# A change to a kernel

A Trainium2 kernel in Tile for eight cores. Each change is traced through the code before it is run; then its result is given, and at the end why.

## The inputs

From the reference program:

~~~python
kernel_name = 'mk_xattn_ffn_d1_seqx_r8_200a4c'
~~~

The reference program's inputs, by name, type and shape, before any split over the cores:

~~~text
x: bfloat16 [4, 256, 128]
ctx_1024: bfloat16 [4, 256, 128]
L0_ffn_gate_w: bfloat16 [128, 8]
L0_ffn_gate_b: bfloat16 [8]
L0_ffn_w1: bfloat16 [8, 128, 512]
L0_ffn_w3: bfloat16 [8, 128, 512]
L0_ffn_w2: bfloat16 [8, 512, 128]
~~~

## The kernel

This version passes the check below.

~~~python
import concourse.bass as bass
import concourse.tile as tile
from concourse import mybir
BF = mybir.dt.bfloat16
F32 = mybir.dt.float32
U32 = mybir.dt.uint32
I32 = mybir.dt.int32
ACT = mybir.ActivationFunctionType
ALU = mybir.AluOpType
AX = mybir.AxisListType
ET = mybir.EngineType
PSUM = bass.MemoryType.PSUM
NEG = -1.0e30
EPS = 1e-5
SC = float(8 ** -0.5)
def input_shard_spec():
    return {
        "x": (("core_a", "core_b"), "hbm", None),
        "ctx_1024": (("core_a", "core_b"), None, None),
    }
def kernel(tc, ins, outs):
    nc = tc.nc
    x, ctx = ins["x"], ins["ctx_1024"]
    gw, gb = ins["L0_ffn_gate_w"], ins["L0_ffn_gate_b"]
    w1, w3, w2 = ins["L0_ffn_w1"], ins["L0_ffn_w3"], ins["L0_ffn_w2"]
    out = outs[0]
    V, S, G, T = nc.vector, nc.scalar, nc.gpsimd, nc.tensor
    with tc.tile_pool(name="const", bufs=1) as cp, tc.tile_pool(name="work", bufs=1) as wp, \
            tc.manual_schedule(engines={ET.PE, ET.Activation, ET.DVE, ET.Pool, ET.SP}):
        xt = cp.tile([128, 128], BF, name="xt")
        vt = cp.tile([128, 2, 128], BF, name="vt")
        gws = cp.tile([128, 8], BF, name="gws")
        gbs = cp.tile([1, 8], BF, name="gbs")
        w1s = cp.tile([128, 8, 512], BF, name="w1s")
        w3s = cp.tile([128, 8, 512], BF, name="w3s")
        w2s = cp.tile([128, 8, 4, 128], BF, name="w2s")
        nc.sync.dma_start(out=xt[:], in_=x[0])
        S.dma_start(out=vt[:], in_=ctx[0].rearrange("(j p) d -> p j d", p=128))
        S.preload_act_table_set("natural_log_exp_and_others")
        for e in range(0, 8, 4):
            nc.sync.dma_start(out=w1s[:, e:e + 4, :], in_=w1[e:e + 4].rearrange("e d f -> d e f"))
            nc.sync.dma_start(out=w3s[:, e:e + 4, :], in_=w3[e:e + 4].rearrange("e d f -> d e f"))
            nc.sync.dma_start(out=w2s[:, e:e + 4], in_=w2[e:e + 4].rearrange("e (p c) d -> p e c d", c=4))
            if e == 0:
                nc.sync.dma_start(out=gws[:], in_=gw[:, :])
                nc.sync.dma_start(out=gbs[:], in_=gb[:].unsqueeze(0))
        ones = cp.tile([128, 128], BF, name="ones")
        V.memset(ones[:], 1.0)
        vaug = cp.tile([128, 2, 16, 9], BF, name="vaug")
        V.memset(vaug[:], 1.0)
        epst = cp.tile([128, 1], F32, name="epst")
        V.memset(epst[:], EPS)
        pmh = cp.tile([128, 2], F32, name="pmh")
        V.memset(pmh[:, 0:1], 0.5)
        V.memset(pmh[:, 1:2], -0.5)
        ident = cp.tile([128, 128], BF, name="ident")
        G.memset(ident[:], 0.0)
        G.affine_select(out=ident[:], in_=ident[:], compare_op=ALU.not_equal, fill=1.0, base=0,
                        pattern=[[-1, 128]], channel_multiplier=1)
        M = cp.tile([128, 384], BF, name="M")
        G.iota(M[:], pattern=[[1, 384]], base=-128, channel_multiplier=-1, allow_small_or_imprecise_dtypes=True)
        G.affine_select(out=M[:], in_=M[:], compare_op=ALU.is_ge, fill=NEG, base=128,
                        pattern=[[-1, 384]], channel_multiplier=1)
        half = G.partition_id() % 2
        B0 = cp.tile([128, 256], BF, name="B0")
        G.tensor_copy(out=B0[:], in_=M[:, bass.ds(128 - half * 128, 256)])
        iota8 = cp.tile([128, 8], F32, name="iota8")
        G.iota(iota8[:], pattern=[[1, 8]], base=0, channel_multiplier=0, allow_small_or_imprecise_dtypes=True)
        hm = cp.tile([128, 4], F32, name="hm")
        V.tensor_reduce(out=hm[:], in_=ident[:].rearrange("p (g i e) -> p i g e", g=4, i=4), axis=AX.XY, op=ALU.add)
        msI = cp.tile([128, 16, 128], BF, name="msI")
        def mk_msI(h):
            V.tensor_scalar(out=msI[:, h, :], in0=ident[:], scalar1=float(2.0 ** (1 - h / 2.0)),
                            scalar2=None, op0=ALU.mult)
        for h in range(8):
            mk_msI(h)
        kTm = wp.tile([128, 4, 256], BF, name="kTm")
        qT = wp.tile([128, 128], BF, name="qT")
        PT = wp.tile([128, 4, 2, 4, 128], BF, name="PT")
        xn = wp.tile([128, 128], BF, name="xn")
        x2 = wp.tile([128, 128], F32, name="x2")
        st2 = wp.tile([128, 4, 6], F32, name="st2")
        rec = wp.tile([128, 16], F32, name="rec")
        at = wp.tile([128, 16, 8], F32, name="at")
        mv2 = wp.tile([128, 2], F32, name="mv2")
        rs2 = wp.tile([128, 2], F32, name="rs2")
        with tc.tile_pool(name="pss", bufs=6, space=PSUM) as ps, \
                tc.tile_pool(name="psm", bufs=2, space=PSUM) as pm:
            sc = {}
            def bias(g, j):
                t = ps.tile([128, 512], F32, name="sc")
                sc[(g, j)] = t
                T.matmul(t[:], lhsT=B0[:, 128 * j:128 * j + 128],
                         rhs=msI[:, 4 * g:4 * g + 4, :].rearrange("p h t -> p (h t)"),
                         start=True, stop=False, skip_group_check=True)
            def score(g, j):
                r = slice(32 * g, 32 * g + 32)
                t = sc[(g, j)]
                for i in range(4):
                    T.matmul(t[:, 128 * i:128 * i + 128], lhsT=kTm[r, i, 128 * j:128 * j + 128], rhs=qT[r, :],
                             start=False, stop=(i == 3), skip_group_check=True, tile_position=(32 * g, 0))
            def expo(g, j):
                S.activation(out=PT[:, g, j].rearrange("p h t -> p (h t)"), in_=sc[(g, j)][:], func=ACT.Exp, scale=SC)
            wup = pm.tile([128, 512], F32, name="sm")
            for k in range(10):
                T.matmul(wup[:, 0:128], lhsT=ones[:], rhs=ones[:], start=True, stop=True)
            st = wp.tile([128, 6], F32, name="st")
            mv = wp.tile([128, 2], F32, name="mv")
            rs = wp.tile([128, 2], F32, name="rs")
            V.bn_stats(out=st[:], in_=xt[:])
            V.bn_aggr(out=mv[:], in_=st[:])
            S.activation(out=rs[:, 0:1], in_=mv[:, 1:2], func=ACT.Ln, bias=epst[:])
            S.activation(out=rs[:, 1:2], in_=rs[:, 0:1], func=ACT.Exp, scale=-0.5)
            for g in range(2):
                for j in range(2):
                    bias(g, j)
            kp = pm.tile([128, 256], BF, name="sm")
            for j in range(2):
                T.transpose(kp[:, 128 * j:128 * j + 128], vt[:, j, :], ident[:])
            V.tensor_scalar(out=kTm[:, 0, :], in0=kp[:], scalar1=hm[:, 0:1], scalar2=None, op0=ALU.mult)
            V.tensor_scalar(out=xn[:], in0=xt[:], scalar1=mv[:, 0:1], scalar2=rs[:, 1:2], op0=ALU.subtract,
                            op1=ALU.mult)
            S.mul(kTm[:, 1, :], kp[:], hm[:, 1:2])
            qp = pm.tile([128, 128], BF, name="sm")
            T.transpose(qp[:], xn[:], ident[:])
            S.mul(kTm[:, 2, :], kp[:], hm[:, 2:3])
            V.tensor_scalar(out=kTm[:, 3, :], in0=kp[:], scalar1=hm[:, 3:4], scalar2=None, op0=ALU.mult)
            V.tensor_copy(out=qT[:], in_=qp[:])
            for h in range(8, 16):
                mk_msI(h)
            V.tensor_copy(out=vaug[:, :, :, 0:8], in_=vt[:].rearrange("p j (h e) -> p j h e", e=8))
            for g in range(2):
                for j in range(2):
                    score(g, j)
            for j in range(2):
                bias(2, j)
            for j in range(2):
                score(2, j)
            for g in range(4):
                for j in range(2):
                    expo(g, j)
                if g == 0:
                    for j in range(2):
                        bias(3, j)
                        score(3, j)
                ao = pm.tile([128, 4, 9], F32, name="sm")
                for i in range(4):
                    for j in range(2):
                        T.matmul(ao[:, i, :], lhsT=PT[:, g, j, i, :], rhs=vaug[:, j, 4 * g + i, :], start=(j == 0),
                                 stop=(j == 1))
                hs, cs = slice(4 * g, 4 * g + 4), slice(32 * g, 32 * g + 32)
                V.reciprocal(out=rec[:, hs], in_=ao[:, :, 8])
                V.tensor_tensor(out=at[:, hs, :], in0=ao[:, :, 0:8],
                                in1=rec[:, hs].unsqueeze(2).broadcast_to([128, 4, 8]), op=ALU.mult)
                V.tensor_tensor(out=x2[:, cs], in0=at[:, hs, :].rearrange("p h e -> p (h e)"), in1=xt[:, cs], op=ALU.add)
                V.bn_stats(out=st2[:, g, :], in_=x2[:, cs])
        xn2 = wp.tile([128, 128], BF, name="xn2")
        xT2 = wp.tile([128, 128], BF, name="xT2")
        cw = wp.tile([128, 8], F32, name="cw")
        y = wp.tile([128, 128], BF, name="y")
        V.bn_aggr(out=mv2[:], in_=st2[:].rearrange("p g s -> p (g s)"))
        S.activation(out=rs2[:, 0:1], in_=mv2[:, 1:2], func=ACT.Ln, bias=epst[:])
        S.activation(out=rs2[:, 1:2], in_=rs2[:, 0:1], func=ACT.Exp, scale=-0.5)
        S.preload_act_table(ACT.Silu)
        V.tensor_scalar(out=xn2[:], in0=x2[:], scalar1=mv2[:, 0:1], scalar2=rs2[:, 1:2], op0=ALU.subtract, op1=ALU.mult)
        with tc.tile_pool(name="pf1", bufs=1, space=PSUM) as pf1, \
                tc.tile_pool(name="pfo", bufs=2, space=PSUM) as pfo, \
                tc.tile_pool(name="pfh", bufs=2, space=PSUM) as pfh, \
                tc.tile_pool(name="hh", bufs=3) as hp:
            wu2 = pfo.tile([128, 512], F32, name="fo")
            for k in range(18):
                T.matmul(wu2[:, 0:128], lhsT=ones[:], rhs=ones[:], start=True, stop=True)
            tp = pf1.tile([128, 128], BF, name="misc")
            T.transpose(tp[:], xn2[:], ident[:])
            V.tensor_copy(out=xT2[:], in_=tp[:])
            h1, h3, sl, hh, fo, fs = {}, {}, {}, {}, {}, {}
            def mm1(e):
                h1[e] = pfh.tile([128, 4, 128], F32, name="h1")
                we = w1s[:, e, :].rearrange("p (f c) -> p c f", c=4)
                for c in range(4):
                    T.matmul(h1[e][:, c, :], lhsT=we[:, c, :], rhs=xT2[:], start=True, stop=True)
            def mm3(e):
                h3[e] = pfh.tile([128, 4, 128], F32, name="h3")
                we = w3s[:, e, :].rearrange("p (f c) -> p c f", c=4)
                for c in range(4):
                    T.matmul(h3[e][:, c, :], lhsT=we[:, c, :], rhs=xT2[:], start=True, stop=True)
            def silu(e):
                sl[e] = hp.tile([128, 4, 128], BF, name="sl")
                S.activation(out=sl[e][:], in_=h1[e][:], func=ACT.Silu)
            def mul(e):
                hh[e] = hp.tile([128, 4, 128], BF, name="hh")
                V.tensor_tensor(out=hh[e][:], in0=sl[e][:], in1=h3[e][:], op=ALU.mult)
            def mm2(e):
                fo[e] = pfo.tile([128, 128], F32, name="fo")
                for c in range(4):
                    T.matmul(fo[e][:], lhsT=hh[e][:, c, :], rhs=w2s[:, e, c, :], start=(c == 0), stop=(c == 3))
            def scale(e):
                fs[e] = hp.tile([128, 128], BF, name="fs")
                S.mul(fs[e][:], fo[e][:], cw[:, e:e + 1])
            acc = pf1.tile([128, 128], F32, name="acc")
            def accum(e):
                T.matmul(acc[:], lhsT=ident[:], rhs=fs[e][:], start=(e == 0), stop=(e == 7))
            mm1(0)
            lg = pf1.tile([128, 8], F32, name="misc")
            T.matmul(lg[:], lhsT=xT2[:], rhs=gws[:], start=True, stop=False)
            T.matmul(lg[:], lhsT=ones[0:1, :], rhs=gbs[:], start=False, stop=True)
            mm1(1)
            mm3(0)
            mm3(1)
            silu(0)
            silu(1)
            mx = wp.tile([128, 8], F32, name="mx")
            lgs = wp.tile([128, 8], F32, name="lgs")
            ix = wp.tile([128, 8], U32, name="ix")
            dd = wp.tile([128, 1], F32, name="dd")
            th = wp.tile([128, 1], F32, name="th")
            ww = wp.tile([128, 2], F32, name="ww")
            ixf = wp.tile([128, 2], F32, name="ixf")
            c0 = wp.tile([128, 8], F32, name="c0")
            V.tensor_copy(out=lgs[:], in_=lg[:])
            V.max_with_indices(mx[:], ix[:], lgs[:])
            V.tensor_tensor(out=dd[:], in0=mx[:, 0:1], in1=mx[:, 1:2], op=ALU.subtract)
            V.tensor_copy(out=ixf[:], in_=ix[:, 0:2])
            S.activation(out=th[:], in_=dd[:], func=ACT.Tanh, scale=0.5)
            mul(0)
            V.tensor_scalar(out=ww[:], in0=pmh[:], scalar1=th[:], scalar2=0.5, op0=ALU.mult, op1=ALU.add)
            V.tensor_scalar(out=c0[:], in0=iota8[:], scalar1=ixf[:, 0:1], scalar2=ww[:, 0:1],
                            op0=ALU.is_equal, op1=ALU.mult)
            V.tensor_scalar(out=cw[:], in0=iota8[:], scalar1=ixf[:, 1:2], scalar2=ww[:, 1:2],
                            op0=ALU.is_equal, op1=ALU.mult)
            V.tensor_tensor(out=cw[:], in0=cw[:], in1=c0[:], op=ALU.add)
            for e in range(8):
                if e + 2 < 8:
                    mm1(e + 2)
                    mm3(e + 2)
                    silu(e + 2)
                if e + 1 < 8:
                    mul(e + 1)
                mm2(e)
                scale(e)
                if e > 0:
                    accum(e - 1)
            accum(7)
            V.tensor_tensor(out=y[:], in0=acc[:], in1=x2[:], op=ALU.add)
        every = wp.tile([128, 8, 128], BF, name="every")
        with tc.collective(replica_groups=[list(range(8))], shared_outs=[every[:]], sems=1) as cc:
            (recv,) = cc.sems
            cc.remote_dma_broadcast_einops(every[:], y[:], remote_sem=recv, repeat="R (a j) f -> S (R a) j f",
                                           sizes={"j": 8})
            cc.wait_inc(recv, 16, acquire=[every[:]])
        nc.sync.dma_start(out=out[:, :, :].flatten().rearrange("(p f) -> p f", p=128),
                          in_=every[:].rearrange("p j f -> p (j f)"))
~~~

## The check

Each version is built for the chip and then run in the instruction-level simulator with its race detector on. The run must end, and the outputs must be finite and agree with the reference within bounds. A version can fail by a data race, a semaphore race, a deadlock, NaN or inf, wrong values, a read of memory that it has not written, or a refusal by the build. The simulator fills memory that was never written with NaN and refuses most reads of bytes that still belong to an earlier tile. Tile gives a tile its slot at its first write; tiles of one tag take their slots in the order in which the code first writes them, while other ready work may be reordered; a deadlock over slots is found when the kernel is built.

## Change 1, to the kernel above

~~~diff
--- before.py
+++ after.py
@@ -13,10 +13,11 @@
 NEG = -1.0e30
 EPS = 1e-5
 SC = float(8 ** -0.5)
+KLIM = 350.0
 def input_shard_spec():
     return {
-        "x": (("core_a", "core_b"), "hbm", None),
-        "ctx_1024": (("core_a", "core_b"), None, None),
+        "x": (("core_b", "hbm"), None, None),
+        "ctx_1024": (("core_b", "hbm"), None, None),
     }
 def kernel(tc, ins, outs):
     nc = tc.nc
@@ -26,15 +27,17 @@
     out = outs[0]
     V, S, G, T = nc.vector, nc.scalar, nc.gpsimd, nc.tensor
     with tc.tile_pool(name="const", bufs=1) as cp, tc.tile_pool(name="work", bufs=1) as wp, \
+            tc.tile_pool(name="ps", bufs=1, space=PSUM) as ps, tc.tile_pool(name="hh", bufs=3) as hp, \
             tc.manual_schedule(engines={ET.PE, ET.Activation, ET.DVE, ET.Pool, ET.SP}):
-        xt = cp.tile([128, 128], BF, name="xt")
+        xab = cp.tile([128, 2, 128], BF, name="xab")
         vt = cp.tile([128, 2, 128], BF, name="vt")
         gws = cp.tile([128, 8], BF, name="gws")
         gbs = cp.tile([1, 8], BF, name="gbs")
         w1s = cp.tile([128, 8, 512], BF, name="w1s")
         w3s = cp.tile([128, 8, 512], BF, name="w3s")
         w2s = cp.tile([128, 8, 4, 128], BF, name="w2s")
-        nc.sync.dma_start(out=xt[:], in_=x[0])
+        for u in range(2):
+            nc.sync.dma_start(out=xab[64 * u:64 * u + 64], in_=x[0, 128 * u:128 * u + 128].rearrange("(s p) d -> p s d", s=2))
         S.dma_start(out=vt[:], in_=ctx[0].rearrange("(j p) d -> p j d", p=128))
         S.preload_act_table_set("natural_log_exp_and_others")
         for e in range(0, 8, 4):
@@ -44,39 +47,47 @@
             if e == 0:
                 nc.sync.dma_start(out=gws[:], in_=gw[:, :])
                 nc.sync.dma_start(out=gbs[:], in_=gb[:].unsqueeze(0))
-        ones = cp.tile([128, 128], BF, name="ones")
+        ones = cp.tile([128, 256], BF, name="ones")
         V.memset(ones[:], 1.0)
-        vaug = cp.tile([128, 2, 16, 9], BF, name="vaug")
-        V.memset(vaug[:], 1.0)
         epst = cp.tile([128, 1], F32, name="epst")
         V.memset(epst[:], EPS)
-        pmh = cp.tile([128, 2], F32, name="pmh")
-        V.memset(pmh[:, 0:1], 0.5)
-        V.memset(pmh[:, 1:2], -0.5)
+        half = V.partition_id() // 4
         ident = cp.tile([128, 128], BF, name="ident")
         G.memset(ident[:], 0.0)
         G.affine_select(out=ident[:], in_=ident[:], compare_op=ALU.not_equal, fill=1.0, base=0,
                         pattern=[[-1, 128]], channel_multiplier=1)
-        M = cp.tile([128, 384], BF, name="M")
-        G.iota(M[:], pattern=[[1, 384]], base=-128, channel_multiplier=-1, allow_small_or_imprecise_dtypes=True)
-        G.affine_select(out=M[:], in_=M[:], compare_op=ALU.is_ge, fill=NEG, base=128,
-                        pattern=[[-1, 384]], channel_multiplier=1)
-        half = G.partition_id() % 2
-        B0 = cp.tile([128, 256], BF, name="B0")
-        G.tensor_copy(out=B0[:], in_=M[:, bass.ds(128 - half * 128, 256)])
-        iota8 = cp.tile([128, 8], F32, name="iota8")
-        G.iota(iota8[:], pattern=[[1, 8]], base=0, channel_multiplier=0, allow_small_or_imprecise_dtypes=True)
-        hm = cp.tile([128, 4], F32, name="hm")
-        V.tensor_reduce(out=hm[:], in_=ident[:].rearrange("p (g i e) -> p i g e", g=4, i=4), axis=AX.XY, op=ALU.add)
+        M = cp.tile([128, 320], BF, name="M")
+        G.iota(M[:], pattern=[[1, 320]], base=-64, channel_multiplier=-1, allow_small_or_imprecise_dtypes=True)
+        u64 = cp.tile([128, 1], F32, name="u64")
+        G.memset(u64[0:64, :], 0.0)
+        G.memset(u64[64:128, :], 64.0)
+        vaug = cp.tile([128, 2, 16, 9], BF, name="vaug")
+        G.memset(vaug[:, :, :, 8:9], 1.0)
+        PT1 = wp.tile([128, 16, 128], BF, name="PT1")
+        G.memset(PT1[:, :, 0:64], 0.0)
         msI = cp.tile([128, 16, 128], BF, name="msI")
         def mk_msI(h):
-            V.tensor_scalar(out=msI[:, h, :], in0=ident[:], scalar1=float(2.0 ** (1 - h / 2.0)),
-                            scalar2=None, op0=ALU.mult)
-        for h in range(8):
-            mk_msI(h)
+            c = float(2.0 ** (1 - h / 2.0))
+            if h < 10:
+                V.tensor_scalar(out=msI[:, h, :], in0=ident[:], scalar1=c, scalar2=None, op0=ALU.mult)
+            else:
+                S.mul(msI[:, h, :], ident[:], c)
+        for h in range(16):
+            if h != 8 and h != 9:
+                mk_msI(h)
+        B0 = cp.tile([128, 256], BF, name="B0")
+        mk = cp.tile([128, 256], BF, name="mk")
+        V.tensor_scalar(out=mk[:], in0=M[:, bass.ds(64 - half * 64, 256)], scalar1=u64[:], scalar2=NEG, op0=ALU.is_gt,
+                        op1=ALU.mult)
+        V.scalar_tensor_tensor(out=B0[:], in0=M[:, bass.ds(64 - half * 64, 256)], scalar=u64[:], in1=mk[:],
+                               op0=ALU.subtract, op1=ALU.add)
+        mk_msI(8)
+        mk_msI(9)
+        xt = wp.tile([128, 128], BF, name="xt")
+        hm = cp.tile([128, 4], F32, name="hm")
         kTm = wp.tile([128, 4, 256], BF, name="kTm")
         qT = wp.tile([128, 128], BF, name="qT")
-        PT = wp.tile([128, 4, 2, 4, 128], BF, name="PT")
+        PT0 = wp.tile([128, 16, 128], BF, name="PT0")
         xn = wp.tile([128, 128], BF, name="xn")
         x2 = wp.tile([128, 128], F32, name="x2")
         st2 = wp.tile([128, 4, 6], F32, name="st2")
@@ -84,169 +95,254 @@
         at = wp.tile([128, 16, 8], F32, name="at")
         mv2 = wp.tile([128, 2], F32, name="mv2")
         rs2 = wp.tile([128, 2], F32, name="rs2")
-        with tc.tile_pool(name="pss", bufs=6, space=PSUM) as ps, \
-                tc.tile_pool(name="psm", bufs=2, space=PSUM) as pm:
-            sc = {}
-            def bias(g, j):
-                t = ps.tile([128, 512], F32, name="sc")
-                sc[(g, j)] = t
-                T.matmul(t[:], lhsT=B0[:, 128 * j:128 * j + 128],
-                         rhs=msI[:, 4 * g:4 * g + 4, :].rearrange("p h t -> p (h t)"),
-                         start=True, stop=False, skip_group_check=True)
-            def score(g, j):
+        ksq = wp.tile([128, 32, 8], F32, name="ksq")
+        ksm = wp.tile([128, 32], F32, name="ksm")
+        kmx = wp.tile([128, 1], F32, name="kmx")
+        vio = wp.tile([128, 1], BF, name="vio")
+        flg = wp.tile([1, 1], I32, name="flg")
+        bk = [ps.tile([128, 512], F32, name=f"bk{k}") for k in range(8)]
+        trb, aob = bk[6], bk[7]
+        ao_all = aob[:, 0:144].rearrange("p (h e) -> p h e", e=9)
+        def flat(ap):
+            return ap.rearrange("p h t -> p (h t)")
+        def bias0(g):
+            T.matmul(bk[g][:], lhsT=B0[:, 0:128], rhs=flat(msI[:, 4 * g:4 * g + 4, :]), start=True, stop=False,
+                     skip_group_check=True)
+        def late(g):
+            return bk[4 + g // 2][:, 256 * (g % 2):256 * (g % 2) + 256]
+        def bias1(g, n):
+            o = bk[4 + g // 2][:, 256 * (g % 2):256 * (g % 2) + 256 * n]
+            T.matmul(o.rearrange("p (h t) -> p h t", t=64), lhsT=B0[:, 128:256], rhs=msI[:, 4 * g:4 * g + 4 * n, 64:128],
+                     start=True, stop=False, skip_group_check=True)
+        def score0(gs, stop=True):
+            for i in range(4):
+                for g in gs:
+                    r = slice(32 * g, 32 * g + 32)
+                    T.matmul(bk[g][:, 128 * i:128 * i + 128], lhsT=kTm[r, i, 0:128], rhs=qT[r, :], start=False,
+                             stop=(stop and i == 3), skip_group_check=True, tile_position=(32 * g, 0))
+        def score1(gs, stop=True):
+            for i in range(4):
+                for g in gs:
+                    r = slice(32 * g, 32 * g + 32)
+                    T.matmul(late(g)[:, 64 * i:64 * i + 64], lhsT=kTm[r, i, 128:256], rhs=qT[r, 64:128], start=False,
+                             stop=(stop and i == 3), skip_group_check=True, tile_position=(32 * g, 0))
+        def exp0(g):
+            S.activation(out=flat(PT0[:, 4 * g:4 * g + 4, :]), in_=bk[g][:], func=ACT.Exp, scale=SC)
+        def exp1(g, n):
+            o = bk[4 + g // 2][:, 256 * (g % 2):256 * (g % 2) + 256 * n]
+            S.activation(out=PT1[:, 4 * g:4 * g + 4 * n, 64:128], in_=o.rearrange("p (h t) -> p h t", t=64), func=ACT.Exp,
+                         scale=SC)
+        def av(g):
+            for h in range(4 * g, 4 * g + 4):
+                T.matmul(ao_all[:, h, :], lhsT=PT0[:, h, :], rhs=vaug[:, 0, h, :], start=True, stop=False)
+                T.matmul(ao_all[:, h, :], lhsT=PT1[:, h, :], rhs=vaug[:, 1, h, :], start=False, stop=True)
+        def finish(g):
+            hs, cs = slice(4 * g, 4 * g + 4), slice(32 * g, 32 * g + 32)
+            ao = ao_all[:, hs, :]
+            V.reciprocal(out=rec[:, hs], in_=ao[:, :, 8])
+            V.tensor_tensor(out=at[:, hs, :], in0=ao[:, :, 0:8],
+                            in1=rec[:, hs].unsqueeze(2).broadcast_to([128, 4, 8]), op=ALU.mult)
+            V.tensor_tensor(out=x2[:, cs], in0=flat(at[:, hs, :]), in1=xt[:, cs], op=ALU.add)
+            V.bn_stats(out=st2[:, g, :], in_=x2[:, cs])
+        def warm(n):
+            for _ in range(n):
+                T.matmul(aob[:, 256:512], lhsT=ones[:, 0:128], rhs=ones[:], start=True, stop=True)
+        warm(4)
+        st = wp.tile([128, 6], F32, name="st")
+        mv = wp.tile([128, 2], F32, name="mv")
+        rs = wp.tile([128, 2], F32, name="rs")
+        xsel = xab[:].rearrange("p s d -> p (s d)")[:, bass.ds(half * 128, 128)]
+        V.tensor_reduce(out=hm[:], in_=ident[:].rearrange("p (g i e) -> p i g e", g=4, i=4), axis=AX.XY, op=ALU.add)
+        V.bn_stats(out=st[:], in_=xsel)
+        V.tensor_copy(out=xt[:], in_=xsel)
+        V.bn_aggr(out=mv[:], in_=st[:])
+        S.activation(out=rs[:, 0:1], in_=mv[:, 1:2], func=ACT.Ln, bias=epst[:])
+        S.activation(out=rs[:, 1:2], in_=rs[:, 0:1], func=ACT.Exp, scale=-0.5)
+        G.tensor_tensor(out=flat(ksq[:]), in0=flat(vt[:]), in1=flat(vt[:]), op=ALU.mult)
+        G.tensor_copy(out=vaug[:, :, :, 0:8], in_=vt[:].rearrange("p j (h e) -> p j h e", e=8))
+        kp = trb[:, 0:128].bitcast(BF)
+        qp = trb[:, 128:192].bitcast(BF)
+        vp = trb[0:1, 256:257]
+        bias0(0)
+        bias1(0, 2)
+        bias0(1)
+        for j in range(2):
+            T.transpose(kp[:, 128 * j:128 * j + 128], vt[:, j, :], ident[:])
+        bias0(2)
+        V.tensor_scalar(out=kTm[:, 0, :], in0=kp, scalar1=hm[:, 0:1], scalar2=None, op0=ALU.mult)
+        V.tensor_scalar(out=xn[:], in0=xt[:], scalar1=mv[:, 0:1], scalar2=rs[:, 1:2], op0=ALU.subtract,
+                        op1=ALU.mult)
+        V.tensor_scalar(out=kTm[:, 1, :], in0=kp, scalar1=hm[:, 1:2], scalar2=None, op0=ALU.mult)
+        S.mul(kTm[:, 2, :], kp, hm[:, 2:3])
+        S.mul(kTm[:, 3, :], kp, hm[:, 3:4])
+        T.transpose(qp, xn[:], ident[:])
+        bias0(3)
+        V.tensor_copy(out=qT[:], in_=qp)
+        V.tensor_reduce(out=ksm[:], in_=ksq[:], axis=AX.X, op=ALU.add)
+        V.tensor_reduce(out=kmx[:], in_=ksm[:], axis=AX.X, op=ALU.max)
+        V.tensor_scalar(out=vio[:], in0=kmx[:], scalar1=KLIM, scalar2=None, op0=ALU.is_gt)
+        score0((0, 1, 2, 3))
+        score1((0, 1))
+        bias1(2, 2)
+        score1((2, 3))
+        warm(2)
+        T.matmul(vp, lhsT=vio[:], rhs=ones[:, 0:1], start=True, stop=True)
+        V.tensor_copy(out=flg[:], in_=vp)
+        exp0(0)
+        exp1(0, 2)
+        exp0(1)
+        exp0(2)
+        exp1(2, 1)
+        av(0)
+        finish(0)
+        warm(3)
+        av(1)
+        finish(1)
+        warm(3)
+        unsafe = nc.values_load(flg[:], engines=[ET.PE, ET.Activation, ET.DVE], min_val=0, max_val=128)
+        exp0(3)
+        exp1(3, 1)
+        av(2)
+        finish(2)
+        av(3)
+        finish(3)
+        with tc.If(unsafe > 0):
+            nmx = wp.tile([128, 16], F32, name="nmx")
+            DG = wp.tile([128, 4, 128], BF, name="DG")
+            s1 = trb[:].rearrange("p (k s) -> p k s", k=2)
+            for g in range(4):
                 r = slice(32 * g, 32 * g + 32)
-                t = sc[(g, j)]
+                for u in range(2):
+                    c = 4 * g + 2 * u
+                    for k in range(2):
+                        T.matmul(s1[:, k, :], lhsT=msI[:, c + k, :], rhs=B0[:], start=(k == 0), stop=False,
+                                 skip_group_check=True)
+                    for k in range(2):
+                        T.matmul(s1[:, k, :], lhsT=qT[r, :], rhs=kTm[r, 2 * u + k, :], start=False, stop=(k == 1),
+                                 skip_group_check=True, tile_position=(32 * g, 0))
+                    V.tensor_reduce(out=nmx[:, c:c + 2], in_=s1, axis=AX.X, op=ALU.max, negate=True)
                 for i in range(4):
-                    T.matmul(t[:, 128 * i:128 * i + 128], lhsT=kTm[r, i, 128 * j:128 * j + 128], rhs=qT[r, :],
-                             start=False, stop=(i == 3), skip_group_check=True, tile_position=(32 * g, 0))
-            def expo(g, j):
-                S.activation(out=PT[:, g, j].rearrange("p h t -> p (h t)"), in_=sc[(g, j)][:], func=ACT.Exp, scale=SC)
-            wup = pm.tile([128, 512], F32, name="sm")
-            for k in range(10):
-                T.matmul(wup[:, 0:128], lhsT=ones[:], rhs=ones[:], start=True, stop=True)
-            st = wp.tile([128, 6], F32, name="st")
-            mv = wp.tile([128, 2], F32, name="mv")
-            rs = wp.tile([128, 2], F32, name="rs")
-            V.bn_stats(out=st[:], in_=xt[:])
-            V.bn_aggr(out=mv[:], in_=st[:])
-            S.activation(out=rs[:, 0:1], in_=mv[:, 1:2], func=ACT.Ln, bias=epst[:])
-            S.activation(out=rs[:, 1:2], in_=rs[:, 0:1], func=ACT.Exp, scale=-0.5)
-            for g in range(2):
-                for j in range(2):
-                    bias(g, j)
-            kp = pm.tile([128, 256], BF, name="sm")
-            for j in range(2):
-                T.transpose(kp[:, 128 * j:128 * j + 128], vt[:, j, :], ident[:])
-            V.tensor_scalar(out=kTm[:, 0, :], in0=kp[:], scalar1=hm[:, 0:1], scalar2=None, op0=ALU.mult)
-            V.tensor_scalar(out=xn[:], in0=xt[:], scalar1=mv[:, 0:1], scalar2=rs[:, 1:2], op0=ALU.subtract,
-                            op1=ALU.mult)
-            S.mul(kTm[:, 1, :], kp[:], hm[:, 1:2])
-            qp = pm.tile([128, 128], BF, name="sm")
-            T.transpose(qp[:], xn[:], ident[:])
-            S.mul(kTm[:, 2, :], kp[:], hm[:, 2:3])
-            V.tensor_scalar(out=kTm[:, 3, :], in0=kp[:], scalar1=hm[:, 3:4], scalar2=None, op0=ALU.mult)
-            V.tensor_copy(out=qT[:], in_=qp[:])
-            for h in range(8, 16):
-                mk_msI(h)
-            V.tensor_copy(out=vaug[:, :, :, 0:8], in_=vt[:].rearrange("p j (h e) -> p j h e", e=8))
-            for g in range(2):
-                for j in range(2):
-                    score(g, j)
-            for j in range(2):
-                bias(2, j)
-            for j in range(2):
-                score(2, j)
-            for g in range(4):
-                for j in range(2):
-                    expo(g, j)
-                if g == 0:
-                    for j in range(2):
-                        bias(3, j)
-                        score(3, j)
-                ao = pm.tile([128, 4, 9], F32, name="sm")
-                for i in range(4):
-                    for j in range(2):
-                        T.matmul(ao[:, i, :], lhsT=PT[:, g, j, i, :], rhs=vaug[:, j, 4 * g + i, :], start=(j == 0),
-                                 stop=(j == 1))
-                hs, cs = slice(4 * g, 4 * g + 4), slice(32 * g, 32 * g + 32)
-                V.reciprocal(out=rec[:, hs], in_=ao[:, :, 8])
-                V.tensor_tensor(out=at[:, hs, :], in0=ao[:, :, 0:8],
-                                in1=rec[:, hs].unsqueeze(2).broadcast_to([128, 4, 8]), op=ALU.mult)
-                V.tensor_tensor(out=x2[:, cs], in0=at[:, hs, :].rearrange("p h e -> p (h e)"), in1=xt[:, cs], op=ALU.add)
-                V.bn_stats(out=st2[:, g, :], in_=x2[:, cs])
+                    V.tensor_scalar(out=DG[:, i, :], in0=ident[:], scalar1=nmx[:, 4 * g + i:4 * g + i + 1],
+                                    scalar2=None, op0=ALU.mult)
+                bias0(g)
+                score0((g,), stop=False)
+                T.matmul(bk[g][:], lhsT=ones[:, 0:128], rhs=flat(DG[:]), start=False, stop=True, skip_group_check=True)
+                exp0(g)
+                bias1(g, 1)
+                score1((g,), stop=False)
+                T.matmul(late(g).rearrange("p (h t) -> p h t", t=64), lhsT=ones[:, 0:128], rhs=DG[:, :, 64:128],
+                         start=False, stop=True, skip_group_check=True)
+                exp1(g, 1)
+                av(g)
+                finish(g)
+        iota8 = cp.tile([128, 8], F32, name="iota8")
+        G.iota(iota8[:], pattern=[[1, 8]], base=0, channel_multiplier=0, allow_small_or_imprecise_dtypes=True)
+        pmh = cp.tile([128, 2], F32, name="pmh")
+        G.memset(pmh[:, 0:1], 0.5)
+        G.memset(pmh[:, 1:2], -0.5)
         xn2 = wp.tile([128, 128], BF, name="xn2")
         xT2 = wp.tile([128, 128], BF, name="xT2")
         cw = wp.tile([128, 8], F32, name="cw")
         y = wp.tile([128, 128], BF, name="y")
+        NP = 5
+        warm(6)
         V.bn_aggr(out=mv2[:], in_=st2[:].rearrange("p g s -> p (g s)"))
         S.activation(out=rs2[:, 0:1], in_=mv2[:, 1:2], func=ACT.Ln, bias=epst[:])
         S.activation(out=rs2[:, 1:2], in_=rs2[:, 0:1], func=ACT.Exp, scale=-0.5)
         S.preload_act_table(ACT.Silu)
         V.tensor_scalar(out=xn2[:], in0=x2[:], scalar1=mv2[:, 0:1], scalar2=rs2[:, 1:2], op0=ALU.subtract, op1=ALU.mult)
-        with tc.tile_pool(name="pf1", bufs=1, space=PSUM) as pf1, \
-                tc.tile_pool(name="pfo", bufs=2, space=PSUM) as pfo, \
-                tc.tile_pool(name="pfh", bufs=2, space=PSUM) as pfh, \
-                tc.tile_pool(name="hh", bufs=3) as hp:
-            wu2 = pfo.tile([128, 512], F32, name="fo")
-            for k in range(18):
-                T.matmul(wu2[:, 0:128], lhsT=ones[:], rhs=ones[:], start=True, stop=True)
-            tp = pf1.tile([128, 128], BF, name="misc")
-            T.transpose(tp[:], xn2[:], ident[:])
-            V.tensor_copy(out=xT2[:], in_=tp[:])
-            h1, h3, sl, hh, fo, fs = {}, {}, {}, {}, {}, {}
-            def mm1(e):
-                h1[e] = pfh.tile([128, 4, 128], F32, name="h1")
-                we = w1s[:, e, :].rearrange("p (f c) -> p c f", c=4)
-                for c in range(4):
-                    T.matmul(h1[e][:, c, :], lhsT=we[:, c, :], rhs=xT2[:], start=True, stop=True)
-            def mm3(e):
-                h3[e] = pfh.tile([128, 4, 128], F32, name="h3")
-                we = w3s[:, e, :].rearrange("p (f c) -> p c f", c=4)
-                for c in range(4):
-                    T.matmul(h3[e][:, c, :], lhsT=we[:, c, :], rhs=xT2[:], start=True, stop=True)
-            def silu(e):
-                sl[e] = hp.tile([128, 4, 128], BF, name="sl")
-                S.activation(out=sl[e][:], in_=h1[e][:], func=ACT.Silu)
-            def mul(e):
-                hh[e] = hp.tile([128, 4, 128], BF, name="hh")
-                V.tensor_tensor(out=hh[e][:], in0=sl[e][:], in1=h3[e][:], op=ALU.mult)
-            def mm2(e):
-                fo[e] = pfo.tile([128, 128], F32, name="fo")
-                for c in range(4):
-                    T.matmul(fo[e][:], lhsT=hh[e][:, c, :], rhs=w2s[:, e, c, :], start=(c == 0), stop=(c == 3))
-            def scale(e):
-                fs[e] = hp.tile([128, 128], BF, name="fs")
-                S.mul(fs[e][:], fo[e][:], cw[:, e:e + 1])
-            acc = pf1.tile([128, 128], F32, name="acc")
-            def accum(e):
-                T.matmul(acc[:], lhsT=ident[:], rhs=fs[e][:], start=(e == 0), stop=(e == 7))
-            mm1(0)
-            lg = pf1.tile([128, 8], F32, name="misc")
-            T.matmul(lg[:], lhsT=xT2[:], rhs=gws[:], start=True, stop=False)
-            T.matmul(lg[:], lhsT=ones[0:1, :], rhs=gbs[:], start=False, stop=True)
-            mm1(1)
-            mm3(0)
-            mm3(1)
-            silu(0)
-            silu(1)
-            mx = wp.tile([128, 8], F32, name="mx")
-            lgs = wp.tile([128, 8], F32, name="lgs")
-            ix = wp.tile([128, 8], U32, name="ix")
-            dd = wp.tile([128, 1], F32, name="dd")
-            th = wp.tile([128, 1], F32, name="th")
-            ww = wp.tile([128, 2], F32, name="ww")
-            ixf = wp.tile([128, 2], F32, name="ixf")
-            c0 = wp.tile([128, 8], F32, name="c0")
-            V.tensor_copy(out=lgs[:], in_=lg[:])
-            V.max_with_indices(mx[:], ix[:], lgs[:])
-            V.tensor_tensor(out=dd[:], in0=mx[:, 0:1], in1=mx[:, 1:2], op=ALU.subtract)
-            V.tensor_copy(out=ixf[:], in_=ix[:, 0:2])
-            S.activation(out=th[:], in_=dd[:], func=ACT.Tanh, scale=0.5)
-            mul(0)
-            V.tensor_scalar(out=ww[:], in0=pmh[:], scalar1=th[:], scalar2=0.5, op0=ALU.mult, op1=ALU.add)
-            V.tensor_scalar(out=c0[:], in0=iota8[:], scalar1=ixf[:, 0:1], scalar2=ww[:, 0:1],
-                            op0=ALU.is_equal, op1=ALU.mult)
-            V.tensor_scalar(out=cw[:], in0=iota8[:], scalar1=ixf[:, 1:2], scalar2=ww[:, 1:2],
-                            op0=ALU.is_equal, op1=ALU.mult)
-            V.tensor_tensor(out=cw[:], in0=cw[:], in1=c0[:], op=ALU.add)
-            for e in range(8):
-                if e + 2 < 8:
-                    mm1(e + 2)
-                    mm3(e + 2)
-                    silu(e + 2)
-                if e + 1 < 8:
-                    mul(e + 1)
-                mm2(e)
+        tp = trb[:, 0:64].bitcast(BF)
+        T.transpose(tp, xn2[:], ident[:])
+        V.tensor_copy(out=xT2[:], in_=tp)
+        h1, h3, sl, hh, fo, fs = {}, {}, {}, {}, {}, {}
+        xs = wp.tile([128, 8, 128], BF, name="xs")
+        xsT = wp.tile([128, 8, 128], BF, name="xsT")
+        def mm1(e):
+            h1[e] = bk[e % 2][:].rearrange("p (c t) -> p c t", c=4)
+            we = w1s[:, e, :].rearrange("p (f c) -> p c f", c=4)
+            for c in range(4):
+                T.matmul(h1[e][:, c, :], lhsT=we[:, c, :], rhs=xT2[:], start=True, stop=True)
+        def mm3(e):
+            h3[e] = bk[2 + e % 2][:].rearrange("p (c t) -> p c t", c=4)
+            we = w3s[:, e, :].rearrange("p (f c) -> p c f", c=4)
+            rhs = xT2[:] if e < NP else xsT[:, e, :]
+            for c in range(4):
+                T.matmul(h3[e][:, c, :], lhsT=we[:, c, :], rhs=rhs, start=True, stop=True)
+        def silu(e):
+            sl[e] = hp.tile([128, 4, 128], BF, name="sl")
+            S.activation(out=sl[e][:], in_=h1[e], func=ACT.Silu)
+        def mul(e):
+            hh[e] = hp.tile([128, 4, 128], BF, name="hh")
+            V.tensor_tensor(out=hh[e][:], in0=sl[e][:], in1=h3[e], op=ALU.mult)
+        acc = aob[:, 0:128]
+        def mm2(e):
+            if e < NP:
+                fo[e] = bk[4 + e % 2][:, 0:128]
+            for c in range(4):
+                if e < NP:
+                    T.matmul(fo[e], lhsT=hh[e][:, c, :], rhs=w2s[:, e, c, :], start=(c == 0), stop=(c == 3))
+                else:
+                    T.matmul(acc, lhsT=hh[e][:, c, :], rhs=w2s[:, e, c, :], start=False,
+                             stop=(e == 7 and c == 3))
+        def scale(e):
+            fs[e] = hp.tile([128, 128], BF, name="fs")
+            S.mul(fs[e][:], fo[e], cw[:, e:e + 1])
+        def accum(e):
+            T.matmul(acc, lhsT=ident[:], rhs=fs[e][:], start=(e == 0), stop=False)
+        mm1(0)
+        lg = trb[:, 256:264]
+        T.matmul(lg, lhsT=xT2[:], rhs=gws[:], start=True, stop=False)
+        T.matmul(lg, lhsT=ones[0:1, 0:128], rhs=gbs[:], start=False, stop=True)
+        mm1(1)
+        mm3(0)
+        mm3(1)
+        silu(0)
+        silu(1)
+        mx = wp.tile([128, 8], F32, name="mx")
+        ix = wp.tile([128, 8], U32, name="ix")
+        dd = wp.tile([128, 1], F32, name="dd")
+        th = wp.tile([128, 1], F32, name="th")
+        ww = wp.tile([128, 2], F32, name="ww")
+        ixf = wp.tile([128, 2], F32, name="ixf")
+        c0 = wp.tile([128, 8], F32, name="c0")
+        c1 = wp.tile([128, 8], F32, name="c1")
+        V.max_with_indices(mx[:], ix[:], lg)
+        G.tensor_tensor(out=dd[:], in0=mx[:, 0:1], in1=mx[:, 1:2], op=ALU.subtract)
+        G.tensor_copy(out=ixf[:], in_=ix[:, 0:2])
+        S.activation(out=th[:], in_=dd[:], func=ACT.Tanh, scale=0.5)
+        G.tensor_scalar(out=ww[:], in0=pmh[:], scalar1=th[:], scalar2=0.5, op0=ALU.mult, op1=ALU.add)
+        G.tensor_scalar(out=c0[:], in0=iota8[:], scalar1=ixf[:, 0:1], scalar2=ww[:, 0:1],
+                        op0=ALU.is_equal, op1=ALU.mult)
+        G.tensor_scalar(out=c1[:], in0=iota8[:], scalar1=ixf[:, 1:2], scalar2=ww[:, 1:2],
+                        op0=ALU.is_equal, op1=ALU.mult)
+        G.tensor_tensor(out=cw[:], in0=c1[:], in1=c0[:], op=ALU.add)
+        for e in range(NP, 8):
+            G.tensor_scalar(out=xs[:, e, :], in0=xn2[:], scalar1=cw[:, e:e + 1], scalar2=None, op0=ALU.mult)
+        mul(0)
+        for e in range(8):
+            if e + 2 < 8:
+                mm1(e + 2)
+                if e + 2 == NP:
+                    xp = trb[:, 0:64 * (8 - NP)].bitcast(BF).rearrange("p (k t) -> p k t", t=128)
+                    for k in range(NP, 8):
+                        T.transpose(xp[:, k - NP, :], xs[:, k, :], ident[:])
+                    V.tensor_copy(out=xsT[:, NP:8, :], in_=xp)
+                mm3(e + 2)
+                silu(e + 2)
+            if e + 1 < 8:
+                mul(e + 1)
+            mm2(e)
+            if e < NP:
                 scale(e)
-                if e > 0:
-                    accum(e - 1)
-            accum(7)
-            V.tensor_tensor(out=y[:], in0=acc[:], in1=x2[:], op=ALU.add)
+            if 0 < e <= NP:
+                accum(e - 1)
+        V.tensor_tensor(out=y[:], in0=acc, in1=x2[:], op=ALU.add)
         every = wp.tile([128, 8, 128], BF, name="every")
         with tc.collective(replica_groups=[list(range(8))], shared_outs=[every[:]], sems=1) as cc:
             (recv,) = cc.sems
             cc.remote_dma_broadcast_einops(every[:], y[:], remote_sem=recv, repeat="R (a j) f -> S (R a) j f",
                                            sizes={"j": 8})
             cc.wait_inc(recv, 16, acquire=[every[:]])
-        nc.sync.dma_start(out=out[:, :, :].flatten().rearrange("(p f) -> p f", p=128),
-                          in_=every[:].rearrange("p j f -> p (j f)"))
+        orows = out[:, :, :].rearrange("b (u h a j) f -> h (b u) a (j f)", u=2, h=2, j=8)
+        for h, eng in ((0, nc.sync), (1, S)):
+            eng.dma_start(out=orows[h], in_=every[64 * h:64 * h + 64].rearrange("p j f -> p (j f)"))
~~~

### Trace

1. The diff, in order.
 - Specs: `x` and `ctx_1024` are sharded on dim 0 by `("core_b", "hbm")`.
 - Pools: `ps` (bufs=1, PSUM) and `hh` (bufs=3) move to the top. `xab` replaces the direct `xt` load.
 - Constants: `M` is 320 wide, `u64` and `mk` are new, and `vaug` is filled by GpSimd.
 - `half = V.partition_id() // 4`. Probabilities split into `PT0` and `PT1`.
 - PSUM: eight tiles `bk0..bk7`; `trb` is bk6, `aob` is bk7.
 - Attention: `bias0/bias1/score0/score1/exp0/exp1/av/finish`, a flag `flg`, and a `tc.If` fallback.
 - FFN: fixed banks, `NP = 5`, routing on GpSimd, experts 5 to 7 pre-scaled through `xs`.
 - Output: two DMAs through `orows`.

2. PSUM space. Eight tiles of 512 fp32 are 2 KiB each, which is 8 banks of 8. No other PSUM pool remains. It fits exactly.

3. Sharding and mask. With the core as (a, b, hbm), the batch is pid % 4 and `half` is pid // 4. Partition q of `xab` with s = half holds row q + 64·half for q < 64, and q + 64 + 64·half above.
 - `M` is c − 64 − q, so the slice from `64 - half * 64` gives k − 64·half − q. Subtracting `u64` gives k − row.
 - `is_gt` against `u64` marks k > row, and NEG is added there. The integers stay within ±256, exact in bf16.
 - The slice ends at 64 + 256 = 320, within M.
 - Queries t < 64 have rows of at most 127, so keys 128..255 are all masked. `G.memset(PT1[:, :, 0:64], 0.0)` supplies exactly those zeros.
 The causal mask holds.

4. First reads. `vaug` column 8 comes from the memset and 0:8 from `G.tensor_copy`. `xt` is copied before `xn` and `finish` use it. Heads 8 and 9 of `msI` are made before `bias0(2)`. `B0` is written whole. `PT1[:, h, 64:128]` is written by `exp1(0, 2)`, `exp1(2, 1)` and `exp1(3, 1)` before the matching `av`. No unwritten byte appears.

5. Written-bits. `bias0(g)` starts a whole bank. `bias1(0, 2)` covers all 512 columns of bk4 with one start, so both `late(0)` and `late(1)` accumulate onto set bits. `bias1(2, 2)` does the same for bk5. In bk7, `warm` starts at columns 256:512 and clears the bits of the bank, but every `av` group has ended by then. Does a later start hit `acc`? The last `warm(6)` precedes `accum(0)`, which starts; `mm2(5)` follows `accum(3)` and adds. The stop falls at e == 7. The sums are right.

6. Bank bk6. `kp` uses columns 0:128, `qp` 128:192, `vp` 256:257, and later `tp`, `lg` and `xp` (0:192). The `lg` pair has no other start into bk6 between its two matmuls. Rewrites of `tp` and `lg` go through the same tile, so Tile's tracking orders them against the readers.

7. Row tiles. Two TensorE writes on one bank need a separate look. `score0((0, 1, 2, 3))`, trip i = 0, writes bk0, bk1, bk2 and bk3 from `tile_position=(32 * g, 0)`: four row tiles in four banks, no overlap. Now `score1((0, 1))`, where `late(g)` is `bk[4 + g // 2][:, 256 * (g % 2):...]`:
 - i = 0, g = 0: row tile 0 writes bk4 columns 0:64.
 - i = 0, g = 1: row tile 32 writes bk4 columns 256:320.
 - i = 1: bk4 64:128 from row tile 0, then 320:384 from row tile 32.
 - i = 3: 192:256, then 448:512.
 All cover 128 partitions, hence every quadrant of one bank. `score1((2, 3))` repeats this in bk5 with row tiles 64 and 96.

8. Does anything order these neighbours? No other engine's instruction lies between them, and both operands are ready. The Trainium skill's TensorE page says matmuls on different row groups run concurrently, about 4 ns apart, and complete in program order. Its PSUM page says that different row tiles may not access one PSUM bank at the same time, that software must synchronise them, and that 4 or more columns raise the collision error; each write here has 64. Disjoint columns do not help, since the bank is the unit. Tile gives two TensorE instructions queue order only. In the earlier code each (g, j) had its own `sc` tile, so row tiles never shared a bank. This suspicion stays open as a bank conflict.

9. The same test for the rest. Within the `If`, each g uses one row tile at a time, and `tensor_reduce` and `exp1(g, 1)` read out the shared banks before the next group's writes. `av` and the FFN use full rows. Only the two `score1` calls are exposed.

10. Slots in `hh`, 3 per tag. `silu(e + 2)` reuses the `sl` slot of e − 1, whose `mul` was issued two trips earlier. `mul(e + 1)` reuses the `hh` slot of e − 2, already read by `mm2`. `scale(e)` takes the `fs` slot of e − 3, read by `accum(e - 3)` in trip e − 2. At e = 3, `xs` is transposed before `mm3(5)`, and GpSimd needs only earlier routing. No cycle forms.

11. Operand legality. GpSimd instructions touch only SBUF: `ksq`, `mx`, `ix`, `cw`, `xs`. `V.max_with_indices` reads `lg` in PSUM as its single tensor input. `unsafe` is loaded on PE, Activation and DVE, the only engines used inside the `If`. Scaling x before w3 commutes with the product and w2, so experts 5 to 7 are weighted correctly.

12. Output. `every` partition is 16·pid + a = 64·h + 16·b + 8·u + a'. `orows[h]` is (b u) = 8 by a = 8 by 1024, matching in order the [64, 1024] source. The ranks differ, [8, 8, 1024] against [64, 1024]; whether the builder takes that is not shown. Element order is right.

13. Weighing. Values, bits, slots and coverage close. Two points remain: the unequal DMA ranks, which rest on unseen builder behaviour, and the adjacent matmuls of different row tiles in bk4 and bk5, which the hardware rule names as a collision on every run. The second leads the forecast, a PSUM bank conflict; the doubt is whether the detector models conflicts inside one engine.

Verdict before the run: it fails with a data race (chance of passing: 45 in 100).

### Result

The version failed with a data race.

~~~text
concourse.bass_interp.WorkerRaceCondition: Worker process crashed during simulation: 1 (exit code 1), 2 (exit code 1), 3 (exit code 1), 4 (exit code 1), 5 (exit code 1), 6 (exit code 1), 7 (exit code 1), 8 (exit code 1)
Worker 1 raised bass_rust.PsumBankConflict: PSUM bank conflict (core 0): PE WRITE(bk4_189) and the earlier PE WRITE(bk4_189) both use PSUM bank 4, partitions 0-31, and nothing orders them: the earlier instruction is PE instruction #58 and engine PE is only synchronized with PE instructions through #22. PSUM collision: two Tensor Engine matmuls from different row tiles (stationary operands at SBUF partitions 0 and 32, tiling mode 32x128) write the same PSUM bank quadrant (partitions 0-127 and 0-127) without ordering. The PE array runs different row tiles of one tiling mode concurrently; on trn2 [cut]
Prior Instruction I-241 :  PE Matmult out=[dt.float32@bk4_189_set:[[512, 128], [1, 64]]] in=[dt.bfloat16@qT_171_set+64:[[128, 32], [1, 64]], dt.bfloat16@kTm_170_set+128:[[1024, 32], [1, 128]]] start_tensor_calc=False stop_tensor_calc=False tile_size=(32, 128) tile_position=(0, 0) ldweights=False  layer=timed_kernel
Current Instruction I-242 :  PE Matmult out=[dt.float32@bk4_189_set+256:[[512, 128], [1, 64]]] in=[dt.bfloat16@qT_171_set+4160:[[128, 32], [1, 64]], dt.bfloat16@kTm_170_set+32896:[[1024, 32], [1, 128]]] start_tensor_calc=False stop_tensor_calc=False tile_size=(32, 128) tile_position=(32, 0) ldweights=False  layer=timed_kernel
Prior Instruction Traceback:
File "kernel.py", line 185, in kernel
score1((0, 1))
File "kernel.py", line 127, in score1
T.matmul(late(g)[:, 64 * i:64 * i + 64], lhsT=kTm[r, i, 128:256], rhs=qT[r, 64:128], start=False,
~~~

## Trying a fix

Steps 7 and 8 found it: I-241 and I-242 are score1's g = 0 and g = 1 writes, stationary partitions 0 and 32, into bk4. Late scores need no row tiles: a zero-padded query per group permits full-array matmuls, curing bk5 and the If too. The message is cut.

~~~diff
--- before.py
+++ after.py
@@ -88,4 +88,6 @@
         kTm = wp.tile([128, 4, 256], BF, name="kTm")
         qT = wp.tile([128, 128], BF, name="qT")
+        qz = wp.tile([128, 4, 64], BF, name="qz")
+        V.memset(qz[:], 0.0)
         PT0 = wp.tile([128, 16, 128], BF, name="PT0")
         xn = wp.tile([128, 128], BF, name="xn")
@@ -124,7 +126,6 @@
             for i in range(4):
                 for g in gs:
-                    r = slice(32 * g, 32 * g + 32)
-                    T.matmul(late(g)[:, 64 * i:64 * i + 64], lhsT=kTm[r, i, 128:256], rhs=qT[r, 64:128], start=False,
-                             stop=(stop and i == 3), skip_group_check=True, tile_position=(32 * g, 0))
+                    T.matmul(late(g)[:, 64 * i:64 * i + 64], lhsT=kTm[:, i, 128:256], rhs=qz[:, g, :], start=False,
+                             stop=(stop and i == 3), skip_group_check=True)
         def exp0(g):
             S.activation(out=flat(PT0[:, 4 * g:4 * g + 4, :]), in_=bk[g][:], func=ACT.Exp, scale=SC)
@@ -179,4 +180,6 @@
         bias0(3)
         V.tensor_copy(out=qT[:], in_=qp)
+        for g in range(4):
+            V.tensor_copy(out=qz[32 * g:32 * g + 32, g, :], in_=qT[32 * g:32 * g + 32, 64:128])
         V.tensor_reduce(out=ksm[:], in_=ksq[:], axis=AX.X, op=ALU.add)
         V.tensor_reduce(out=kmx[:], in_=ksm[:], axis=AX.X, op=ALU.max)
~~~

Every write to bk4 and bk5 now uses all 128 rows, so no two row tiles meet there; score0 keeps one row tile per bank. Rows outside group g multiply zeros, and hm still selects head i, so the sums are unchanged. qz adds 512 bytes per partition and is wholly written by memset before its four copies. The remaining risk is a fault later in the attention, routing or output code that the early stop hid. Chance of passing: 80 in 100.

The patched version passed the check.

The run confirms that full-array late scores no longer conflict in bk4 and bk5; the patched version was not run on a chip. The patch cures the fault: `score1` issues no row tiles. It gives up their concurrency and adds a memset and four copies. "curing bk5 and the If too" overstates: inside the `If`, `exp1(g, 1)` reads out each group's late bank before the next group's writes, so nothing there needed a cure.

## Why change 1 failed

The deciding rule is that different row tiles of one tiling mode run concurrently and must not write one bank quadrant unordered, even at disjoint columns; the Trainium skill's PSUM page and the message both give it. The first kernel gave each (g, j) its own `sc` tile, and a reused slot was first read out by `expo`.

A chip would show the fault too: that page reports error 1004 at four or more fp32 columns per matmul.

The trace in hindsight. The forecast was right. Step 8 decided it, on the columns worked out in step 7.

Step 8 is false in "row tiles never shared a bank": eight `sc` tiles on `bufs=6` make (3, 0) and (3, 1) reuse earlier slots, protected by the `expo` reads. Step 9 is false in "the FFN use full rows": the gate-bias matmul takes `lhsT=ones[0:1, 0:128]`, one row. Its conclusion that only the two `score1` calls are exposed agrees with the patched version's pass.

The first result settles step 13's doubt: the detector does check two writes of one engine. Step 12's doubt over ranks, a guess about the builder, is settled by the failing run itself: the build comes first, and that version was built with those DMAs and reached the simulator.

To carry over. When a change packs score blocks of several `tile_position` row tiles into fewer PSUM tiles, list the bank and the row tile of each neighbouring matmul; two row tiles of one tiling mode in one bank quadrant need an ordering between them, even at disjoint columns.
